# A change to a kernel

A Trainium2 kernel in Tile. Each change is traced through the code before it is run; then its result is given, and at the end why.

## The inputs

From the reference program:

~~~python
kernel_name = 'mk_sandwich_d1_jaxref_r4_36db59'
~~~

The reference program's inputs, by name, type and shape:

~~~text
L0_attn_x: float32 [8, 512, 512]
L0_attn_W_dkv: float32 [512, 128]
L0_attn_b_dkv: float32 [128]
L0_attn_W_dq: float32 [512, 128]
L0_attn_b_dq: float32 [128]
L0_attn_W_uk: float32 [128, 0]
L0_attn_b_uk: float32 [0]
L0_attn_W_uv: float32 [128, 512]
L0_attn_b_uv: float32 [512]
L0_attn_W_uq: float32 [128, 0]
L0_attn_b_uq: float32 [0]
L0_attn_W_qr: float32 [128, 512]
L0_attn_b_qr: float32 [512]
L0_attn_W_kr: float32 [512, 512]
L0_attn_b_kr: float32 [512]
L0_attn_W_o: float32 [512, 512]
L0_attn_b_o: float32 [512]
L0_ffn_SU_ug: float32 [512]
L0_ffn_SU_dp: float32 [2048]
L0_ffn_Wscale_ug: float32 [4096]
L0_ffn_Wscale_dp: float32 [512]
L0_ffn_W_up: float32 [2048, 512]
L0_ffn_W_gate: float32 [2048, 512]
L0_ffn_W_down: float32 [512, 2048]
~~~

## The kernel

This version passes the check below. Parts that the changes do not touch are left out, as marked.

~~~python
import math
from contextlib import ExitStack
import concourse.bass as bass
import concourse.tile as tile
from concourse import mybir
from concourse.bass import ds, ts
from concourse.masks import make_identity
from concourse._compat import with_exitstack
F32 = mybir.dt.float32
BF16 = mybir.dt.bfloat16
I32 = mybir.dt.int32
AF = mybir.ActivationFunctionType
ALU = mybir.AluOpType
AX = mybir.AxisListType
P = 128
NB, S, D = 8, 512, 512
DH, GH = 32, 4
NK = D // P
NT = S // P
INTER = 2048
NI = INTER // P
EPS = 1e-5
QSCALE = 1.0 / math.sqrt(DH)
C_BDKV, C_BDQ, C_BKR, C_BQR = 0, 1, 2, 6
C_SU, C_SUDP, C_WSU, C_WSG, C_BUV, C_END = 10, 14, 30, 46, 62, 66
# ... lines 26 to 45 left out
):
    nc = tc.nc
    PSUM = bass.MemoryType.PSUM
    const = ctx.enter_context(tc.tile_pool(name="const", bufs=1))
    stat = ctx.enter_context(tc.tile_pool(name="stat", bufs=12))
    dram = ctx.enter_context(tc.tile_pool(name="x1", bufs=1, space=bass.MemoryType.DRAM))
    x1d = [dram.tile([S, D], F32, name=f"x1d{b}", tag=f"x1d{b}") for b in range(NB)]
    ident = const.tile([P, P], F32, name="ident")
    make_identity(nc, ident)
    nhalf = const.tile([P, NT], F32, name="nhalf")
    nc.vector.memset(nhalf, -0.5)
    pv = const.tile([P, C_END], F32, name="pv")
    nc.gpsimd.dma_start(out=pv, in_=pvec)
    h128 = const.tile([P, P], F32, name="h128")
    wsdp_bc = const.tile([P, D], F32, name="wsdp_bc")
    su = const.tile([P, NK, 1], F32, name="su")
    wsu = const.tile([P, NI], F32, name="wsu")
    bqs = const.tile([P, NK], F32, name="bqs")
    def scales():
        nc.vector.tensor_scalar_mul(bqs, pv[:, C_BQR : C_BQR + NK], QSCALE)
        nc.vector.tensor_scalar_mul(su[:, :, 0], pv[:, C_SU : C_SU + NK], 1.0 / math.sqrt(D))
        nc.vector.tensor_mul(wsu, pv[:, C_WSU : C_WSU + NI], pv[:, C_SUDP : C_SUDP + NI])
        nc.vector.tensor_scalar_mul(wsu, wsu, 1.0 / math.sqrt(INTER))
    eps = const.tile([P, NT], F32, name="eps")
    nc.vector.memset(eps, EPS)
    zero = const.tile([P, NT], F32, name="zero")
    nc.vector.memset(zero, 0.0)
    qkv = ctx.enter_context(tc.tile_pool(name="a_qkv", bufs=2))
    xpool = ctx.enter_context(tc.tile_pool(name="a_x", bufs=1))
    xt_p = ctx.enter_context(tc.tile_pool(name="a_xt", bufs=2))
    def bn(dst, src, name):
        st = stat.tile([P, 6], F32, tag="st", name=f"st_{name}")
        nc.vector.bn_stats(out=st, in_=src)
        nc.vector.bn_aggr(out=dst, in_=st)
    def inverse_std(mv, n, name):
        rs = stat.tile([P, NT], F32, tag="rs", name=f"rs_{name}")
        nc.vector.tensor_add(rs[:, :n], mv[:, :n, 1], eps[:, :n])
        nc.gpsimd.tensor_tensor(rs[:, :n], rs[:, :n], nhalf[:, :n], ALU.pow)
        return rs
    def shift_of(mv, rs, n, name):
        sh = stat.tile([P, NT], F32, tag="sh", name=f"sh_{name}")
        nc.vector.tensor_mul(sh[:, :n], mv[:, :n, 0], rs[:, :n])
        nc.vector.tensor_sub(sh[:, :n], zero[:, :n], sh[:, :n])
        return sh
    NP = NB // 2
    NH = NI // 2
# ... lines 92 to 95 left out
    wdd = dram.tile([P, NI * D], F32, name="wdd", tag="wdd")
    def load_unit(p, i, what):
        u = units.index((p, i, what))
        pool, tag = (xpool, "x") if u % 3 == 0 else (xt_p, "xT")
        t = pool.tile([P, NT, D], F32, tag=tag, name=f"w_{p}_{i}_{what}")
        w = t.rearrange("p t d -> p (t d)").rearrange("p (s k m) -> p s k m", k=2, m=P)
        wt[p, i, what] = w
        if p > 0:
            nc.sync.dma_start(
                out=w[:, 0:7].rearrange("p s k m -> p (s k m)"), in_=wsd[i, what]
            )
            return
        for h in range(2):
            nc.sync.dma_start(
                out=w[:, 2 * h : 2 * h + 2].rearrange("p s k m -> p (s k) m"),
                in_=wsrc[what][:, ts(i + h * NH, P)].rearrange("(k p) m -> p k m", p=P),
            )
    def combine(i, what):
        w = wt[0, i, what]
        nc.gpsimd.tensor_add(w[:, S1], w[:, S3], w[:, A22])
        nc.gpsimd.tensor_sub(w[:, S3], w[:, A11], w[:, S3])
        nc.gpsimd.tensor_sub(w[:, S2], w[:, S1], w[:, A11])
        nc.gpsimd.tensor_sub(w[:, S4], w[:, A12], w[:, S2])
    def keep_unit(i, what):
        wsd[i, what] = dram.tile([P, 7 * 2 * P], F32, name=f"wsd_{i}_{what}", tag=f"wsd{i}{what}")
        nc.sync.dma_start(
            out=wsd[i, what], in_=wt[0, i, what][:, 0:7].rearrange("p s k m -> p (s k m)")
        )
    rows = [(b, t) for b in range(NB) for t in range(NT)]
    room = {}
    xrow, xflat, xb = {}, {}, {}
    def in_load(j):
        b, t = rows[j]
        xrow[j] = room["xin"](f"xin_{b}_{t}")
        nc.sync.dma_start(out=xrow[j], in_=x1d[b][ts(t, P), :])
    def in_stats(j):
        mv = stat.tile([P, NT, 2], F32, tag="mvf", name=f"mvf_{j}")
        bn(mv[:, 0, :], xrow[j], f"f{j}")
        xrow[j] = xrow[j], mv, inverse_std(mv, 1, f"f{j}")
    def in_norm(j):
        xr_, mv, rs = xrow[j]
        sh = shift_of(mv, rs, 1, f"f{j}")
        nc.scalar.activation(xr_, xr_, AF.Identity, bias=sh[:, 0:1], scale=rs[:, 0:1])
        xrow[j] = xr_
    def in_flip(j):
        ps = room["bank"](f"fxt_{j}").rearrange("p (k q) -> p k q", k=NK)
        for k in range(NK):
            nc.tensor.transpose(ps[:, k, :], xrow[j][:, ts(k, P)], ident)
        xflat[j] = room["flat"](f"xflat_{j}")
        nc.vector.tensor_mul(xflat[j], ps, su.to_broadcast([P, NK, P]))
    def in_had(j):
        b, t = rows[j]
        if t == 0:
            xb[b] = qkv.tile([P, NK, S], F32, tag=("kT", "qT")[b % 2], name=f"xb_{b}")
        ps = room["bank"](f"fxh_{j}").rearrange("p (k q) -> p k q", k=NK)
        nc.tensor.matmul(ps, lhsT=h128, rhs=xflat[j], start=True, stop=True)
        z, a = room["z"](f"xz_{j}"), room["a"](f"xa_{j}")
        nc.scalar.copy(z, ps)
        zv = z.rearrange("p (a t) q -> p a t q", t=2)
        av = a.rearrange("p (a t) q -> p a t q", t=2)
        nc.gpsimd.tensor_add(av[:, :, 0, :], zv[:, :, 0, :], zv[:, :, 1, :])
        nc.gpsimd.tensor_sub(av[:, :, 1, :], zv[:, :, 0, :], zv[:, :, 1, :])
        d = xb[b][:, :, ts(t, P)]
        nc.gpsimd.tensor_add(d[:, 0:2, :], a[:, 0:2, :], a[:, 2:4, :])
        nc.gpsimd.tensor_sub(d[:, 2:4, :], a[:, 0:2, :], a[:, 2:4, :])
    ops = {}
    def operand(p, k):
        b11, b21 = xb[2 * p][:, 0:2], xb[2 * p][:, 2:4]
        b12, b22 = xb[2 * p + 1][:, 0:2], xb[2 * p + 1][:, 2:4]
        if k == 0:
            ops[p] = {"B11": b11, "B21": b21, "B22": b22}
        o = ops[p]
        if k % 2 == 0:
            o["home"] = qkv.tile([P, NT, D], F32, tag="v", name=f"T{k + 1}_{p}")
        o[f"T{k + 1}"] = o["home"][:, 2 * (k % 2) : 2 * (k % 2) + 2]
        a, b = [(b12, b11), (b22, o.get("T1")), (b22, b12), (b21, o.get("T2"))][k]
        nc.vector.tensor_sub(o[f"T{k + 1}"], a, b)
    with ExitStack() as actx:
        wa = actx.enter_context(tc.tile_pool(name="wa", bufs=1))
        row = actx.enter_context(tc.tile_pool(name="a_row", bufs=4))
        cproj = actx.enter_context(tc.tile_pool(name="a_c", bufs=1))
        rp = actx.enter_context(tc.tile_pool(name="a_rope", bufs=3))
        pp = actx.enter_context(tc.tile_pool(name="a_p", bufs=1))
        fo = actx.enter_context(tc.tile_pool(name="a_fold", bufs=1))
        op = actx.enter_context(tc.tile_pool(name="a_o", bufs=2))
        sm = actx.enter_context(tc.tile_pool(name="a_sm", bufs=2))
        ps_s = actx.enter_context(tc.tile_pool(name="ps_s", bufs=3, space=PSUM))
        ps_o = actx.enter_context(tc.tile_pool(name="ps_o", bufs=1, space=PSUM))
        ps_f = actx.enter_context(tc.tile_pool(name="ps_f", bufs=1, space=PSUM))
        rdram = actx.enter_context(
            tc.tile_pool(name="rd", bufs=2, space=bass.MemoryType.DRAM)
# ... lines 187 to 189 left out
        def load_x(b, by=1):
            xs[b] = xpool.tile([P, NT, D], F32, tag="x", name=f"x{b}")
            xv = x[b].rearrange("(c p) d -> p c d", p=P)
            for c in range(0, NT, by):
                nc.sync.dma_start(out=xs[b][:, c : c + by, :], in_=xv[:, c : c + by, :])
        def load_row(b, t):
            xr[b, t] = row.tile([P, D], F32, tag="xr", name=f"xr_{b}_{t}", bufs=2)
            nc.sync.dma_start(out=xr[b, t], in_=x[b, ts(t, P), :])
        load_x(0)
        wdkv_sb = wa.tile([P, NK, P], F32, name="wdkv_sb")
        wdq_sb = wa.tile([P, NK, P], F32, name="wdq_sb")
        wkr_sb = wa.tile([P, NK, D], F32, name="wkr_sb")
        wuv_sb = wa.tile([P, D], F32, name="wuv_sb")
        wqr_sb = wa.tile([P, D], F32, name="wqr_sb")
        wo_sb = wa.tile([P, NK, D], F32, name="wo_sb")
        cs = wa.tile([P, 2, S], F32, name="cs")
# ... lines 206 to 211 left out
        nc.sync.dma_start(out=wo_sb, in_=wo.rearrange("(k p) m -> p k m", p=P))
        nc.sync.dma_start(out=h128, in_=had)
        nc.sync.dma_start(out=wsdp_bc, in_=ws_dp.partition_broadcast(P))
        ident_b = wa.tile([P, P], BF16, name="ident_b")
        ones_b = wa.tile([P, P], BF16, name="ones_b")
        ones_f = wa.tile([P, DH], F32, name="ones_f")
        bo3 = wa.tile([P, D], BF16, name="bo3")
        parts = []
        for i in range(2):
            parts.append(wa.tile([P, NT, GH, DH], BF16, name=f"parts{i}"))
# ... lines 222 to 224 left out
        def bank(wide, name):
            if wide or end:
                return ps_s.tile([P, 2, S], F32, tag="s", name=name)[:, 0, :]
            return ps_f.tile([P, S], F32, tag="f", name=name)
        made = []
        def out_bias_in():
            lin = rp.tile([P, S], F32, tag="lin", name="bo_in")
            nc.sync.dma_start(out=lin, in_=b_o.partition_broadcast(P))
            rep = rp.tile([P, S], F32, tag="rot", name="buv_rep", bufs=2)
            repv = rep.rearrange("p (k q) -> p k q", k=NK)
            for k in range(NK):
                nc.vector.tensor_scalar(
                    repv[:, k, :], ident, 0.0, pv[:, C_BUV + k : C_BUV + k + 1], ALU.mult, ALU.add
                )
            made.append((lin, repv))
        def out_bias():
            lin, repv = made.pop()
            ps = bank(False, "ps_bo")
            for k in range(NK):
                nc.tensor.matmul(
                    ps, lhsT=repv[:, k, :], rhs=wo_sb[:, k, :], start=(k == 0), stop=(k == NK - 1)
                )
            nc.vector.tensor_add(lin, ps, lin)
            hi = rp.tile([P, S], F32, tag="rot", name="bo_hi", bufs=2)
            def upper_row():
                nc.vector.tensor_single_scalar(
                    hi.bitcast(I32), lin.bitcast(I32), -65536, op=ALU.bitwise_and
                )
            upper_row()
            nc.vector.tensor_scalar_mul(bo3, hi, ident[:, 0:1])
            nc.vector.tensor_sub(lin, lin, hi)
            upper_row()
            nc.vector.scalar_tensor_tensor(bo3, hi, ident[:, 1:2], bo3, ALU.mult, ALU.add)
            nc.vector.tensor_sub(lin, lin, hi)
            nc.vector.scalar_tensor_tensor(bo3, lin, ident[:, 2:3], bo3, ALU.mult, ALU.add)
        stats = {}
        def x_stats(b, t):
            if t == 0:
                stats[b] = stat.tile([P, NT, 2], F32, tag="mvx", name=f"mvx_{b}")
            bn(stats[b][:, t, :], xs[b][:, t, :], f"x{b}_{t}")
            if t == NT - 1:
                stats[b] = stats[b], inverse_std(stats[b], NT, f"x{b}")
        def x_shift(b):
            mv, rs = stats[b]
            stats[b] = rs, shift_of(mv, rs, NT, f"x{b}")
        def x_norm(b, t):
            rs, sh = stats[b]
            xn[b, t] = row.tile([P, D], F32, tag="xn", name=f"xn_{b}_{t}", bufs=3)
            nc.scalar.activation(
                xn[b, t], xs[b][:, t, :], AF.Identity, bias=sh[:, t : t + 1], scale=rs[:, t : t + 1]
            )
        def x_flip(b, t, wide=False):
            if t == 0:
                xT[b] = xt_p.tile([P, NK, S], F32, tag="xT", name=f"xT_{b}")
            ps = bank(wide, f"xt_{b}_{t}").rearrange("p (k q) -> p k q", k=NK)
            for k in range(NK):
                nc.tensor.transpose(ps[:, k, :], xn[b, t][:, ts(k, P)], ident)
            def leave():
                nc.scalar.copy(xT[b][:, :, ts(t, P)], ps)
            if wide:
                return leave
            leave()
        def compress(b, what, wide=False):
            w, col = {"ckv": (wdkv_sb, C_BDKV), "cq": (wdq_sb, C_BDQ)}[what]
            ps = bank(wide, f"ps_{what}_{b}")
            for k in range(NK):
                nc.tensor.matmul(
                    ps, lhsT=w[:, k, :], rhs=xT[b][:, k, :], start=(k == 0), stop=(k == NK - 1)
                )
            c = cproj.tile([P, S], F32, tag=what, name=f"{what}_{b}")
            nc.scalar.activation(c, ps, AF.Identity, bias=pv[:, col : col + 1])
            cT[b, what] = c
        def rotate(dst, ps, bias, scale, name, second=None):
            lin = rp.tile([P, S], F32, tag="lin", name=f"lin_{name}")
            nc.scalar.activation(lin, ps, AF.Identity, bias=bias, scale=scale)
            def rest():
                rot = rp.tile([P, S], F32, tag="rot", name=f"rot_{name}", bufs=2)
                nc.vector.stream_shuffle(rot, lin, swap)
                nc.gpsimd.tensor_mul(lin, lin, cs[:, 0, :])
                (second or nc.gpsimd).tensor_mul(rot, rot, cs[:, 1, :])
                nc.gpsimd.tensor_add(dst, lin, rot)
            turns.append(rest)
        turns = []
        def turn():
            while turns:
                turns.pop(0)()
        def key(b, g, wide=False):
            if g == 0:
                kT[b] = qkv.tile([P, NK, S], F32, tag="kT", name=f"kT_{b}")
            ps = bank(wide, f"ps_k_{b}_{g}")
            for k in range(NK):
                nc.tensor.matmul(
                    ps,
                    lhsT=wkr_sb[:, k, ts(g, P)],
                    rhs=xT[b][:, k, :],
                    start=(k == 0),
                    stop=(k == NK - 1),
                )
            rotate(
                kT[b][:, g, :], ps, pv[:, C_BKR + g : C_BKR + g + 1], 1.0, f"k{b}_{g}",
                nc.vector if wide else None,
            )
        def query(b, g, wide=False):
            if g == 0:
                qT[b] = qkv.tile([P, NK, S], F32, tag="qT", name=f"qT_{b}")
            ps = bank(wide, f"ps_q_{b}_{g}")
            nc.tensor.matmul(
                ps, lhsT=wqr_sb[:, ts(g, P)], rhs=cT[b, "cq"], start=True, stop=True
            )
            rotate(
                qT[b][:, g, :], ps, bqs[:, g : g + 1], QSCALE, f"q{b}_{g}",
                nc.vector if wide else None,
            )
        def value(b, t, wide=False):
            if t == 0:
                vv[b] = qkv.tile([P, NT, D], F32, tag="v", name=f"v_{b}")
            ps = bank(wide, f"ps_v_{b}_{t}")
            nc.tensor.matmul(
                ps, lhsT=cT[b, "ckv"][:, ts(t, P)], rhs=wuv_sb, start=True, stop=True
            )
            nc.scalar.copy(vv[b][:, t, :], ps)
        NF = D // 16
        folds = []
        def fold_load(n):
            w = fo.tile([P, NI, NF], F32, tag="w", name=f"fw_{n}")
            nc.sync.dma_start(
                out=w, in_=w_downT[:, ts(n, NF)].rearrange("(c p) m -> p c m", p=P)
            )
            folds.append((n, w))
        def fold(n):
            _, w = folds.pop(0)
            ps = bank(False, f"fd_{n}").rearrange("p (c m) -> p c m", c=NI)
            nc.tensor.matmul(ps, lhsT=h128, rhs=w, start=True, stop=True)
            z = fo.tile([P, NI, NF], F32, tag="z", name=f"fz_{n}")
            a = fo.tile([P, NI, NF], F32, tag="a", name=f"fa_{n}")
            nc.scalar.copy(z, ps)
            def level(src, dst, h):
                sv = src.rearrange("p (a t b) n -> p a t (b n)", t=2, b=h)
                dv = dst.rearrange("p (a t b) n -> p a t (b n)", t=2, b=h)
                nc.vector.tensor_add(dv[:, :, 0, :], sv[:, :, 0, :], sv[:, :, 1, :])
                nc.vector.tensor_sub(dv[:, :, 1, :], sv[:, :, 0, :], sv[:, :, 1, :])
            def keep():
                nc.sync.dma_start(
                    out=wdd.rearrange("p (c m) -> p c m", c=NI)[:, :, ts(n, NF)], in_=w
                )
            levels.extend(
                [
                    lambda: level(z, a, 1),
                    lambda: level(a, z, 2),
                    lambda: level(z, a, 4),
                    lambda: level(a, w, 8),
                    keep,
                ]
            )
        levels = []
        brow, nms, pt, o_ps, o_sb, rec = {}, {}, {}, {}, {}, {}
        NG = NB * NK
        def row_max(n, qc):
            b, g = divmod(n, NK)
            if qc == 0:
                nms[n] = sm.tile([P, NT, GH], F32, tag="nm", name=f"nm_{n}")
            sp = [
                ps_s.tile([P, 2, S], F32, tag="s", name=f"s_{n}_{qc}_{h}") for h in range(2)
            ]
            for j in range(GH):
                rows = slice(j * DH, (j + 1) * DH)
                nc.tensor.matmul(
                    sp[j // 2][:, j % 2, :],
                    lhsT=qT[b][rows, g, ts(qc, P)],
                    rhs=kT[b][rows, g, :],
                    start=True,
                    stop=True,
                )
            for h in range(2):
                nc.vector.tensor_reduce(
                    nms[n][:, qc, 2 * h : 2 * h + 2], sp[h], AX.X, ALU.max, negate=True
                )
        def split(n):
            m, rest = parts[n % 2], nms[n]
            for i in range(2):
                nc.gpsimd.tensor_copy(m[:, :, :, i], rest)
                nc.gpsimd.tensor_sub(rest, rest, m[:, :, :, i])
            nc.gpsimd.tensor_copy(m[:, :, :, 2], rest)
        def bias_rows(n):
            ps = ps_f.tile([P, NT, P], BF16, tag="f", name=f"ps_b_{n}")
            for qc in range(NT):
                nc.tensor.transpose(
                    ps[:, qc, :], parts[n % 2][:, qc].rearrange("p j r -> p (j r)"), ident_b
                )
            brow[n] = sm.tile([P, NT, P], BF16, tag="brow", name=f"brow_{n}")
            nc.scalar.copy(brow[n], ps)
        def scores_t(n, c):
            b, g = divmod(n, NK)
            sp = [
                ps_s.tile([P, 2, S], F32, tag="s", name=f"t_{n}_{c}_{h}") for h in range(2)
            ]
            for j in range(GH):
                rows = slice(j * DH, (j + 1) * DH)
                nc.tensor.matmul(
                    sp[j // 2][:, j % 2, :],
                    lhsT=ones_b[rows, :],
                    rhs=brow[n][rows].rearrange("p t q -> p (t q)"),
                    start=True,
                    stop=False,
                )
            for j in range(GH):
                rows = slice(j * DH, (j + 1) * DH)
                nc.tensor.matmul(
                    sp[j // 2][:, j % 2, :],
                    lhsT=kT[b][rows, g, ts(c, P)],
                    rhs=qT[b][rows, g, :],
                    start=False,
                    stop=True,
                )
            for h in range(2):
                pt[n, c, h] = pp.tile(
                    [P, 2, S], F32, tag=f"p{c % 2}{h}", name=f"p_{n}_{c}_{h}", bufs=3 - c % 2
                )
                nc.scalar.activation(pt[n, c, h], sp[h], AF.Exp)
        def add_up(n, c):
            for j in range(GH):
                into = pt[n, c - 1, j // 2][:, j % 2, :]
                nc.gpsimd.tensor_add(into, into, pt[n, c, j // 2][:, j % 2, :])
        def weigh(n, c):
            b, g = divmod(n, NK)
            if c == 0:
                o_ps[n] = ps_o.tile([P, S], F32, tag="o", name=f"ops_{n}")
            for j in range(GH):
                nc.tensor.matmul(
                    o_ps[n][j * DH : (j + 1) * DH, :],
                    lhsT=vv[b][:, c, ds(g * P + j * DH, DH)],
                    rhs=pt[n, c, j // 2][:, j % 2, :],
                    start=(c == 0),
                    stop=(c == NT - 1),
                )
            if c == NT - 1:
                o_sb[n] = op.tile([P, S], F32, tag="osb", name=f"osb_{n}")
                nc.scalar.copy(o_sb[n], o_ps[n])
        def sums(n):
            ps = ps_f.tile([P, S], F32, tag="f", name=f"l_{n}")
            for c in (0, 2):
                for j in range(GH):
                    nc.tensor.matmul(
                        ps[j * DH : (j + 1) * DH, :],
                        lhsT=ones_f,
                        rhs=pt[n, c, j // 2][:, j % 2, :],
                        start=c == 0,
                        stop=c == 2,
                    )
            rec[n] = op.tile([P, S], F32, tag="rec", name=f"rec_{n}")
            if n == NG - 1:
                nc.vector.reciprocal(rec[n], ps)
                return
            nc.scalar.copy(rec[n], ps)
            lc[n] = sm.tile([P, S // DH], F32, tag="lc", name=f"lc_{n}")
            for j in range(GH):
                rows = slice(j * DH, (j + 1) * DH)
                nc.sync.dma_start(out=lc[n][rows, :], in_=rec[n][j * DH : j * DH + 1, :])
        def invert(n):
            rc = sm.tile([P, S // DH], F32, tag="rc", name=f"rc_{n}")
            nc.vector.reciprocal(rc, lc[n])
            rd = rdram.tile([GH, S], F32, tag="rd", name=f"rd_{n}")
            nc.sync.dma_start(out=rd.rearrange("j (c e) -> (j c) e", c=DH), in_=rc)
            for j in range(GH):
                rows = slice(j * DH, (j + 1) * DH)
                nc.sync.dma_start(out=rec[n][rows, :], in_=rd[j].partition_broadcast(DH))
        lc, oT, ys = {}, {}, {}
        def divide(n):
            b, g = divmod(n, NK)
            if g == 0:
                oT[b] = op.tile([P, NK, S], F32, tag="oT", name=f"oT_{b}", bufs=1)
            nc.vector.tensor_mul(oT[b][:, g, :], o_sb[n], rec[n])
        def out_part(ps, b, qc, k):
            if k == 0:
                nc.tensor.matmul(ps, lhsT=ones_b, rhs=bo3, start=True, stop=False)
            nc.tensor.matmul(
                ps,
                lhsT=oT[b][:, k, ts(qc, P)],
                rhs=wo_sb[:, k, :],
                start=False,
                stop=(k == NK - 1),
            )
        def out_copy(ps, b, qc):
            ys[b, qc] = row.tile([P, D], F32, tag="y", name=f"y_{b}_{qc}")
            nc.scalar.copy(ys[b, qc], ps)
        def out_proj(b, qc):
            ps = bank(False, f"ps_y_{b}_{qc}")
            for k in range(NK):
                out_part(ps, b, qc, k)
            out_copy(ps, b, qc)
        def out_stats(b, qc):
            mv = stat.tile([P, NT, 2], F32, tag="mvy", name=f"mvy_{b}_{qc}")
            bn(mv[:, 0, :], ys[b, qc], f"y{b}_{qc}")
            ys[b, qc] = ys[b, qc], (mv, inverse_std(mv, 1, f"y{b}_{qc}"))
            load_row(b, qc)
        def out_shift(b, qc):
            y, (mv, rs) = ys[b, qc]
            ys[b, qc] = y, rs, shift_of(mv, rs, 1, f"y{b}_{qc}")
        def residual(b, qc):
            y, rs, sh = ys.pop((b, qc))
            nc.scalar.activation(y, y, AF.Identity, bias=sh[:, 0:1], scale=rs[:, 0:1])
            nc.gpsimd.tensor_add(y, xr[b, qc], y)
            ys[b, qc] = y
        def store(b, qc):
            nc.sync.dma_start(out=x1d[b][ts(qc, P), :], in_=ys.pop((b, qc)))
        AHEAD = NT + 2
        awake = stat.tile([P, NT], F32, tag="sh", name="awake")
        nc.scalar.activation(awake, nhalf, AF.Exp)
        mv0, norm0 = [], []
        def first_shift(t):
            norm0[t] = norm0[t], shift_of(mv0[t], norm0[t], 1, f"x0_{t}")
        for t in range(NT):
            mv0.append(stat.tile([P, NT, 2], F32, tag="mvx", name=f"mvx_0_{t}"))
            bn(mv0[t][:, 0, :], xs[0][:, t, :], f"x0_{t}")
            norm0.append(inverse_std(mv0[t], 1, f"x0_{t}"))
            if t > 0:
                first_shift(t - 1)
        first_shift(NT - 1)
        leaves = []
        for t in range(NT):
            xn[0, t] = row.tile([P, D], F32, tag="xn", name=f"xn_0_{t}", bufs=3)
            rs, sh = norm0[t]
            nc.scalar.activation(
                xn[0, t], xs[0][:, t, :], AF.Identity, bias=sh[:, 0:1], scale=rs[:, 0:1]
            )
            if leaves:
                leaves.pop()()
            leaves.append(x_flip(0, t, True))
        leaves.pop()()
        load_x(1, NT)
        scales()
        nc.vector.memset(ones_b, 1.0)
        nc.vector.memset(ones_f, 1.0)
        nc.vector.tensor_copy(ident_b, ident)
        for m in parts:
            nc.vector.memset(m, 0.0)
        compress(0, "cq", True)
        key(0, 0, True)
        turn()
        query(0, 0, True)
        turn()
        compress(0, "ckv", True)
        key(0, 1, True)
        turn()
        query(0, 1, True)
        turn()
        for t in range(NT):
            x_stats(1, t)
        row_max(0, 0)
        value(0, 0)
        x_shift(1)
        row_max(0, 1)
        key(0, 2)
        row_max(0, 2)
        turn()
        query(0, 2)
        row_max(0, 3)
        split(0)
        for t in range(NT - 1):
            x_norm(1, t)
        turn()
        x_flip(1, 0)
        row_max(1, 0)
        row_max(1, 1)
        bias_rows(0)
        BETWEEN = {
            0: (x_flip, 1, 1), 2: (value, 0, 2), 4: (x_flip, 1, 2),
            8: (query, 1, 0), 10: (query, 1, 1), 12: (query, 1, 2),
        }
        BEHIND = {
            0: (value, 0, 1), 1: (key, 0, 3), 2: (query, 0, 3), 3: (value, 0, 3),
            4: (x_flip, 1, 3), 5: (compress, 1, "cq"), 6: (key, 1, 0), 7: (out_proj, -1, 0),
            8: (out_proj, -1, 1), 9: (out_proj, -1, 2), 10: (out_proj, -1, 3),
            11: (key, 1, 1), 12: (compress, 1, "ckv"), 13: (value, 1, 0), 14: (key, 1, 2),
            15: (x_flip, 2, 0),
        }
        OUT = {7: 0, 8: 1, 9: 2, 10: 3}
        def piece(table, b, i):
            if b == 0 and table is BEHIND and i == 7:
                out_bias_in()
            if b == 0 and table is BEHIND and i == 8:
                out_bias()
            if i in table:
                fn, d, what = table[i]
                if 0 <= b + d < NB:
                    fn(b + d, what)
            if table is BETWEEN and i in (6, 14):
                fold(2 * b + (i == 14))
            if b == NB - 1 and (i, table is BEHIND) in ENTRY:
                enter(*ENTRY[i, table is BEHIND])
        places = [
            (0, False), (4, False), (4, True), (5, True), (6, True), (8, False), (10, False),
            (11, True), (12, False), (12, True), (13, True), (14, True), (15, True),
        ]
        ENTRY = {place: divmod(s, 2) for s, place in enumerate(places)}
        room["xin"] = lambda name: row.tile([P, D], F32, tag="xn", name=name, bufs=3)
        room["flat"] = lambda name: rp.tile([P, S], F32, tag="lin", name=name).rearrange(
# ... lines 622 to 624 left out
        room["z"] = lambda name: rp.tile([P, S], F32, tag="rot", name=name, bufs=2).rearrange(
            "p (k q) -> p k q", k=NK
        )
        room["bank"] = lambda name: bank(False, name)
        def enter(j, had):
            if had:
                in_had(j)
                return
            in_flip(j)
            if j + 3 < 2 * NT:
                in_load(j + 3)
            if j + 1 < 2 * NT:
                in_norm(j + 1)
            if j + 2 < 2 * NT:
                in_stats(j + 2)
        def early(b, i):
            if b > 0 and i - 3 in OUT:
                residual(b - 1, OUT[i - 3])
            if b + 2 < NB:
                if 12 <= i < 15:
                    x_norm(b + 2, i - 12)
            if i == 1 and 0 < b + 1 < NB:
                x_norm(b + 1, 3)
        def later(b, i):
            if b > 0 and i - 1 in OUT:
                out_stats(b - 1, OUT[i - 1])
            if b > 0 and i - 2 in OUT:
                out_shift(b - 1, OUT[i - 2])
            if b > 0 and i - 5 in OUT:
                store(b - 1, OUT[i - 5])
            if b + 2 < NB:
                if i == 4:
                    load_x(b + 2, NT)
                elif 7 <= i < 11:
                    x_stats(b + 2, i - 7)
                elif i == 11:
                    x_shift(b + 2)
        for t in range(NG * NT):
            n, c = divmod(t, NT)
            b, i = divmod(t, NK * NT)
            if b == NB - 1 and i == NK * NT - AHEAD + 1:
                end.append(True)
            scores_t(n, c)
            early(b, i)
            turn()
            if c == 0 and n > 1:
                invert(n - 2)
            if c == 3 and n > 1:
                divide(n - 2)
            if t > 0:
                weigh(*divmod(t - 1, NT))
            if c % 2 == 1:
                add_up(n, c)
            if c == 1 and n > 0:
                sums(n - 1)
            elif c == NT - 1:
                if n + 1 < NG:
                    bias_rows(n + 1)
            else:
                piece(BETWEEN, b, i)
            u = t + AHEAD
            if u < NG * NT:
                row_max(*divmod(u, NT))
                if u % NT == NT - 1:
                    split(u // NT)
            turn()
            later(b, i)
            if levels:
                levels.pop(0)()
            if i in (2, 11):
                fold_load(2 * b + (i == 11))
            if b == NB - 2 and i == 13:
                for j in range(3):
                    in_load(j)
            elif b == NB - 2 and i == 14:
                in_stats(0)
            elif b == NB - 2 and i == 15:
                in_norm(0)
                in_stats(1)
            elif b == NB - 1 and 2 <= i < 5:
                load_unit(*units[i - 2])
            elif b == NB - 1 and i == 8:
                combine(*units[0][1:])
            piece(BEHIND, b, i)
            if n == NG - 1 and c == 2:
                invert(NG - 2)
        weigh(NG - 1, NT - 1)
        b = NB - 1
        last = [
            ps_s.tile([P, 2, S], F32, tag="s", name=f"ps_y_{b}_{h}") for h in range(2)
        ]
        last = [last[qc // 2][:, qc % 2, :] for qc in range(NT)]
        while levels:
            levels.pop(0)()
        in_had(6)
        for k in range(NK):
            if k == 1:
                in_flip(7)
            elif k == 2:
                in_had(7)
                divide(NG - 2)
                sums(NG - 1)
                divide(NG - 1)
            for qc in range(NT):
                out_part(last[qc], b, qc, k)
# ... lines 730 to 740 left out
    fw = fctx.enter_context(tc.tile_pool(name="fw", bufs=1, reuse_waits="tile"))
    fs = fctx.enter_context(tc.tile_pool(name="fs", bufs=1, reuse_waits="tile"))
    ps_y = fctx.enter_context(tc.tile_pool(name="ps_y", bufs=1, space=PSUM, reuse_waits="tile"))
    ps_u = fctx.enter_context(tc.tile_pool(name="ps_u", bufs=4, space=PSUM, reuse_waits="tile"))
    def ubank(name):
        return ps_u.tile([P, S], F32, tag="u", name=name)
    room["xin"] = lambda name: fs.tile([P, D], F32, tag="xin", name=name, bufs=3)
    for j in range(2 * NT, 2 * NT + 3):
        in_load(j)
    y0 = [fs.tile([P, D], F32, tag=f"fy{t}", name=f"fy_0_{t}") for t in range(NT)]
    r0 = [fs.tile([P, D], F32, tag=f"xres{t}", name=f"xres_0_{t}") for t in range(2)]
    psy0 = [ps_y.tile([P, D], F32, tag=f"y{t}", name=f"psy_0_{t}") for t in range(NT)]
    ubank("u0")
    wd = fw.tile([P, NI, D], F32, name="wd")
    def wd_load(i):
        for f in (i, i + NH):
            nc.sync.dma_start(out=wd[:, f, :], in_=wdd[:, ts(f, D)])
    room["flat"] = lambda name: fs.tile([P, NK, P], F32, tag="xflat", name=name)
    room["z"] = lambda name: fs.tile([P, NK, P], F32, tag="xz", name=name)
    room["a"] = lambda name: fs.tile([P, NK, P], F32, tag="xa", name=name)
    room["bank"] = ubank
    def product(p, i, what, n, slot, b):
        w, rhs = wt[p, i, what], ops[p][b]
        ps = ubank(f"{what}{n}_{p}_{i}")
        for k in range(2):
            nc.tensor.matmul(
                ps, lhsT=w[:, slot, k, :], rhs=rhs[:, k, :], start=k == 0, stop=k == 1
            )
        return ps
    gs = {}
    waiting = {b: [] for b in range(NB)}
    free = list(range(20))
    turn_of = [0]
    now = [0]
    def seven(p, i, what, filler):
        def temp(n):
            return fs.tile([P, S], F32, tag=n, name=f"{n}{what}_{p}_{i}")
        def use(c, b, half):
            f = i + half * NH
            if what == "g":
                wsg = pv[:, C_WSG + f : C_WSG + f + 1]
                s = fs.tile([P, S], F32, tag="sig", name=f"s_{b}_{f}", bufs=5)
# ... lines 783 to 785 left out
            else:
                home = free.pop(0)
                g = fs.tile([P, S], F32, tag=f"g{home}", name=f"g_{b}_{f}")
                nc.vector.scalar_tensor_tensor(
                    g, c, wsu[:, f : f + 1], gs.pop((b, f)), ALU.mult, ALU.mult
                )
                waiting[b].append((f, g, home, now[0]))
        bA, bB = 2 * p, 2 * p + 1
        m1, m5 = temp("m1"), temp("m5")
# ... lines 795 to 811 left out
    def down():
        b = turn_of[0]
        if b == NB - 1 or not waiting[b] or waiting[b][0][3] >= now[0]:
            return
        f, g, home, _ = waiting[b].pop(0)
        if b not in psy:
            psy[b] = 0, psy0 if b == 0 else [
                ps_y.tile([P, D], F32, tag=f"y{t}", name=f"psy_{b}_{t}") for t in range(NT)
# ... lines 820 to 830 left out
    def finish(b, ps):
        y = y0 if b == 0 else [
            fs.tile([P, D], F32, tag=f"fy{t}", name=f"fy_{b}_{t}") for t in range(NT)
# ... lines 834 to 836 left out
        def norms():
            mv = stat.tile([P, NT, 2], F32, tag="mvo", name=f"mvo_{b}", bufs=2)
            r = []
            for t in range(NT):
                r.append(
                    r0[t] if b == 0 and t < 2
                    else fs.tile([P, D], F32, tag=f"xres{t}", name=f"xres_{b}_{t}")
                )
                nc.sync.dma_start(out=r[t], in_=x1d[b][ts(t, P), :])
                bn(mv[:, t, :], y[t], f"o{b}_{t}")
            rs = inverse_std(mv, NT, f"o{b}")
            def close():
                sh = shift_of(mv, rs, NT, f"o{b}")
                for t in range(NT):
                    nc.scalar.activation(
                        y[t], y[t], AF.Identity, bias=sh[:, t : t + 1], scale=rs[:, t : t + 1]
                    )
                    nc.gpsimd.tensor_add(y[t], r[t], y[t])
                    nc.sync.dma_start(out=out[b, ts(t, P), :], in_=y[t])
            ends.append(close)
        ends.append(norms)
    def proceed():
        if ends:
            ends.pop(0)()
    CUTS = [0, 1, 2, 3, 5, 6, 8, 9, 10, 11, 12, 13, 14, 15, 16, 16, 16]
    FIRST_CUTS = [0, 0, 1, 2, 3, 5, 6, 8, 9, 10, 11, 12, 13, 14, 15, 16, 16]
    first = 2 * NT
    wd_load(0)
    wd_load(1)
    for u, (p, i, what) in enumerate(units):
        slot = u % (2 * NH)
        last = slot == 2 * NH - 1
        cuts = CUTS if p else FIRST_CUTS
        now[0] = u
        if 1 <= u and u + 2 < len(units):
            load_unit(*units[u + 2])
        if p == 0 and u + 1 < 2 * NH:
            combine(*units[u + 1][1:])
        def filler():
            down()
            proceed()
            if u == 0:
                in_stats(first)
                in_norm(first)
                in_stats(first + 1)
            if 0 < u < 4:
                wd_load(2 * u)
                wd_load(2 * u + 1)
            if p + 1 < NP:
                for s in range(cuts[slot], cuts[slot + 1]):
                    j = 2 * NT * (p + 1) + s // 2
                    if s % 2 == 0:
                        in_flip(j)
                        if j + 3 < len(rows):
                            in_load(j + 3)
                        if j + 1 < len(rows):
                            in_norm(j + 1)
                        if j + 2 < len(rows):
                            in_stats(j + 2)
                    else:
                        in_had(j)
                if last:
                    operand(p + 1, 0)
                    operand(p + 1, 1)
        seven(p, i, what, filler)
        if p == 0:
            keep_unit(i, what)
        if last and p + 1 < NP:
            operand(p + 1, 2)
            operand(p + 1, 3)
        down()
    b = NB - 1
    blocks = [(f, g) for f, g, _, _ in waiting[b]]
    def down_rows(ps, t, lo, hi):
        for n in range(lo, hi):
            f, g = blocks[n]
            nc.tensor.matmul(
                ps, lhsT=g[:, ts(t, P)], rhs=wd[:, f, :], start=n == 0, stop=n == NI - 1
            )
    def end_rows(ps, t, eng):
        y = fs.tile([P, D], F32, tag=f"fy{t}", name=f"fy_{b}_{t}")
        nc.vector.tensor_mul(y, ps, wsdp_bc)
        mv = stat.tile([P, NT, 2], F32, tag="mvf", name=f"mvz_{t}")
        bn(mv[:, 0, :], y, f"z{t}")
        rs = inverse_std(mv, 1, f"z{t}")
        sh = shift_of(mv, rs, 1, f"z{t}")
        nc.scalar.activation(y, y, AF.Identity, bias=sh[:, 0:1], scale=rs[:, 0:1])
        eng.tensor_add(y, rest[t], y)
        nc.sync.dma_start(out=out[b, ts(t, P), :], in_=y)
    now[0] = len(units)
    ps = ubank("psz_0")
    down_rows(ps, 0, 0, NI - 2)
# ... lines 929 to 934 left out
    for t in range(NT):
        rest.append(fs.tile([P, D], F32, tag=f"xres{t}", name=f"xres_{b}_{t}"))
        nc.sync.dma_start(out=rest[t], in_=x1d[b][ts(t, P), :])
    for t in range(NT):
        if t + 1 < NT:
            following = ubank(f"psz_{t + 1}")
            down_rows(following, t + 1, 0, NI)
        end_rows(ps, t, nc.vector if t == NT - 1 else nc.gpsimd)
        ps = following
def _rope_table():
    import numpy as np
    inv = np.float32(1.0) / np.float32(10000.0) ** (
        np.arange(0, DH, 2, dtype=np.float32) / np.float32(DH)
    )
    f = np.arange(S, dtype=np.float32)[:, None] * inv[None, :].astype(np.float32)
    emb = np.concatenate([f, f], axis=-1).T.astype(np.float64)
    sign = np.where(np.arange(DH) < DH // 2, -1.0, 1.0)[:, None]
    t = np.stack([np.cos(emb), np.sin(emb) * sign], axis=1).astype(np.float32)
    return np.ascontiguousarray(np.tile(t, (P // DH, 1, 1)))
def _hadamard():
    import numpy as np
    h = np.ones((1, 1), np.float32)
    while h.shape[0] < P:
        h = np.block([[h, h], [h, -h]])
    return np.ascontiguousarray(h.astype(np.float32))
def kernel(**inputs):
# ... lines 961 to 964 left out
    at = lambda n: a["L0_attn_" + n]
# ... lines 966 to 986 left out
    for name, v in given.items():
        v = np.ascontiguousarray(v)
        arrays[f"in_{name}"] = v
        args.append(
            nc.dram_tensor(f"in_{name}", v.shape, mybir.dt.from_np(v.dtype), kind="ExternalInput").ap()
        )
    args.append(nc.dram_tensor("out_0", (NB, S, D), F32, kind="ExternalOutput").ap())
# ... lines 994 to 998 left out
~~~

## The check

Each version is built for the chip and then run in the instruction-level simulator with its race detector on. The run must end, and the outputs must be finite and agree with the reference within bounds. A version can fail by a data race, a semaphore race, a deadlock, NaN or inf, wrong values, a read of memory that it has not written, or a refusal by the build. The simulator fills memory that was never written with NaN and refuses most reads of bytes that still belong to an earlier tile. Tile gives a tile its slot at its first write; tiles of one tag take their slots in the order in which the code first writes them, while other ready work may be reordered; a deadlock over slots is found when the kernel is built. The race detector takes semaphore waits and drains, with what follows from them, as order. Queue order serves between TensorE's matmuls and transposes, except in the row-tile case below; on another engine it does not order a compute instruction's write after an earlier compute instruction's read, whatever the distance. It also counts as data races, when nothing orders them, two engines on one PSUM bank and 32-partition quadrant, reads included; two matmuls from different row tiles of one tiling mode into one bank and quadrant; and two Pool instructions in which different Q7 cores both read or both write the same 16 partitions, the cores being counted from each operand's start partition. A wait on an engine's compute instruction covers its earlier compute instructions. Most reads of SBUF or PSUM bytes last written under another tensor's name are refused, padding included.

## Change 1, to the kernel above

~~~diff
--- before.py
+++ after.py
@@ -132,11 +132,26 @@
         mv = stat.tile([P, NT, 2], F32, tag="mvf", name=f"mvf_{j}")
         bn(mv[:, 0, :], xrow[j], f"f{j}")
         xrow[j] = xrow[j], mv, inverse_std(mv, 1, f"f{j}")
+    def in_shift(j):
+        xr_, mv, rs = xrow[j]
+        xrow[j] = xr_, rs, shift_of(mv, rs, 1, f"f{j}")
     def in_norm(j):
-        xr_, mv, rs = xrow[j]
-        sh = shift_of(mv, rs, 1, f"f{j}")
+        xr_, rs, sh = xrow[j]
         nc.scalar.activation(xr_, xr_, AF.Identity, bias=sh[:, 0:1], scale=rs[:, 0:1])
         xrow[j] = xr_
+    def in_step(j, had, n):
+        if had:
+            in_had(j)
+            if j + 2 < n:
+                in_shift(j + 2)
+            return
+        in_flip(j)
+        if j + 3 < n:
+            in_load(j + 3)
+        if j + 1 < n:
+            in_norm(j + 1)
+        if j + 2 < n:
+            in_stats(j + 2)
     def in_flip(j):
         ps = room["bank"](f"fxt_{j}").rearrange("p (k q) -> p k q", k=NK)
         for k in range(NK):
@@ -226,11 +241,11 @@
             if wide or end:
                 return ps_s.tile([P, 2, S], F32, tag="s", name=name)[:, 0, :]
             return ps_f.tile([P, S], F32, tag="f", name=name)
-        made = []
+        made, small = [], []
         def out_bias_in():
-            lin = rp.tile([P, S], F32, tag="lin", name="bo_in")
+            lin = row.tile([P, S], F32, tag="y", name="bo_in")
             nc.sync.dma_start(out=lin, in_=b_o.partition_broadcast(P))
-            rep = rp.tile([P, S], F32, tag="rot", name="buv_rep", bufs=2)
+            rep = row.tile([P, S], F32, tag="y", name="buv_rep")
             repv = rep.rearrange("p (k q) -> p k q", k=NK)
             for k in range(NK):
                 nc.vector.tensor_scalar(
@@ -245,18 +260,23 @@
                     ps, lhsT=repv[:, k, :], rhs=wo_sb[:, k, :], start=(k == 0), stop=(k == NK - 1)
                 )
             nc.vector.tensor_add(lin, ps, lin)
-            hi = rp.tile([P, S], F32, tag="rot", name="bo_hi", bufs=2)
+            hi = row.tile([P, S], F32, tag="y", name="bo_hi")
             def upper_row():
                 nc.vector.tensor_single_scalar(
                     hi.bitcast(I32), lin.bitcast(I32), -65536, op=ALU.bitwise_and
                 )
-            upper_row()
-            nc.vector.tensor_scalar_mul(bo3, hi, ident[:, 0:1])
-            nc.vector.tensor_sub(lin, lin, hi)
-            upper_row()
-            nc.vector.scalar_tensor_tensor(bo3, hi, ident[:, 1:2], bo3, ALU.mult, ALU.add)
-            nc.vector.tensor_sub(lin, lin, hi)
-            nc.vector.scalar_tensor_tensor(bo3, lin, ident[:, 2:3], bo3, ALU.mult, ALU.add)
+            def keep(src, r):
+                if r == 0:
+                    nc.vector.tensor_scalar_mul(bo3, src, ident[:, 0:1])
+                else:
+                    nc.vector.scalar_tensor_tensor(
+                        bo3, src, ident[:, r : r + 1], bo3, ALU.mult, ALU.add
+                    )
+            for r in range(2):
+                small.append(upper_row)
+                small.append(lambda r=r: keep(hi, r))
+                small.append(lambda: nc.vector.tensor_sub(lin, lin, hi))
+            small.append(lambda: keep(lin, 2))
         stats = {}
         def x_stats(b, t):
             if t == 0:
@@ -445,6 +465,10 @@
             for j in range(GH):
                 into = pt[n, c - 1, j // 2][:, j % 2, :]
                 nc.gpsimd.tensor_add(into, into, pt[n, c, j // 2][:, j % 2, :])
+        def add_pairs(n):
+            for h in range(2):
+                into = pt[n, 2, h]
+                nc.vector.tensor_add(into, into, pt[n, 0, h])
         def weigh(n, c):
             b, g = divmod(n, NK)
             if c == 0:
@@ -460,15 +484,15 @@
             if c == NT - 1:
                 o_sb[n] = op.tile([P, S], F32, tag="osb", name=f"osb_{n}")
                 nc.scalar.copy(o_sb[n], o_ps[n])
-        def sums(n):
+        def sums(n, parts=(2,)):
             ps = ps_f.tile([P, S], F32, tag="f", name=f"l_{n}")
-            for c in (0, 2):
+            for c in parts:
                 for j in range(GH):
                     nc.tensor.matmul(
                         ps[j * DH : (j + 1) * DH, :],
                         lhsT=ones_f,
                         rhs=pt[n, c, j // 2][:, j % 2, :],
-                        start=c == 0,
+                        start=c == parts[0],
                         stop=c == 2,
                     )
             rec[n] = op.tile([P, S], F32, tag="rec", name=f"rec_{n}")
@@ -558,6 +582,9 @@
         nc.vector.tensor_copy(ident_b, ident)
         for m in parts:
             nc.vector.memset(m, 0.0)
+        for t in range(NT):
+            x_stats(1, t)
+        x_shift(1)
         compress(0, "cq", True)
         key(0, 0, True)
         turn()
@@ -568,28 +595,24 @@
         turn()
         query(0, 1, True)
         turn()
-        for t in range(NT):
-            x_stats(1, t)
         row_max(0, 0)
         value(0, 0)
-        x_shift(1)
         row_max(0, 1)
         key(0, 2)
         row_max(0, 2)
-        turn()
         query(0, 2)
         row_max(0, 3)
+        turn()
         split(0)
-        for t in range(NT - 1):
+        for t in range(2):
             x_norm(1, t)
-        turn()
         x_flip(1, 0)
         row_max(1, 0)
         row_max(1, 1)
         bias_rows(0)
         BETWEEN = {
-            0: (x_flip, 1, 1), 2: (value, 0, 2), 4: (x_flip, 1, 2),
-            8: (query, 1, 0), 10: (query, 1, 1), 12: (query, 1, 2),
+            0: (x_flip, 1, 1), 1: (value, 0, 2), 4: (x_flip, 1, 2),
+            8: (query, 1, 0), 9: (query, 1, 1), 12: (query, 1, 2),
         }
         BEHIND = {
             0: (value, 0, 1), 1: (key, 0, 3), 2: (query, 0, 3), 3: (value, 0, 3),
@@ -599,19 +622,21 @@
             15: (x_flip, 2, 0),
         }
         OUT = {7: 0, 8: 1, 9: 2, 10: 3}
+        FOLDS = [3, 8, 13, 18, 24, 29] + [
+            NK * NT * b + i for b in range(2, NB - 1) for i in (5, 13)
+        ]
+        READ = [0] + [max(f + 4, g - 3) for f, g in zip(FOLDS, FOLDS[1:])]
         def piece(table, b, i):
-            if b == 0 and table is BEHIND and i == 7:
-                out_bias_in()
             if b == 0 and table is BEHIND and i == 8:
                 out_bias()
             if i in table:
                 fn, d, what = table[i]
                 if 0 <= b + d < NB:
                     fn(b + d, what)
-            if table is BETWEEN and i in (6, 14):
-                fold(2 * b + (i == 14))
+            if table is BETWEEN and NK * NT * b + i in FOLDS:
+                fold(FOLDS.index(NK * NT * b + i))
             if b == NB - 1 and (i, table is BEHIND) in ENTRY:
-                enter(*ENTRY[i, table is BEHIND])
+                in_step(*ENTRY[i, table is BEHIND], 2 * NT)
         places = [
             (0, False), (4, False), (4, True), (5, True), (6, True), (8, False), (10, False),
             (11, True), (12, False), (12, True), (13, True), (14, True), (15, True),
@@ -626,25 +651,14 @@
             "p (k q) -> p k q", k=NK
         )
         room["bank"] = lambda name: bank(False, name)
-        def enter(j, had):
-            if had:
-                in_had(j)
-                return
-            in_flip(j)
-            if j + 3 < 2 * NT:
-                in_load(j + 3)
-            if j + 1 < 2 * NT:
-                in_norm(j + 1)
-            if j + 2 < 2 * NT:
-                in_stats(j + 2)
         def early(b, i):
             if b > 0 and i - 3 in OUT:
                 residual(b - 1, OUT[i - 3])
             if b + 2 < NB:
-                if 12 <= i < 15:
-                    x_norm(b + 2, i - 12)
-            if i == 1 and 0 < b + 1 < NB:
-                x_norm(b + 1, 3)
+                if i >= 14:
+                    x_norm(b + 2, i - 14)
+            if i < 2 and 0 < b + 1 < NB:
+                x_norm(b + 1, i + 2)
         def later(b, i):
             if b > 0 and i - 1 in OUT:
                 out_stats(b - 1, OUT[i - 1])
@@ -665,42 +679,56 @@
             if b == NB - 1 and i == NK * NT - AHEAD + 1:
                 end.append(True)
             scores_t(n, c)
-            early(b, i)
             turn()
             if c == 0 and n > 1:
                 invert(n - 2)
             if c == 3 and n > 1:
                 divide(n - 2)
+            last_steps = t + AHEAD >= NG * NT
+            if last_steps:
+                piece(BETWEEN, b, i)
             if t > 0:
                 weigh(*divmod(t - 1, NT))
             if c % 2 == 1:
                 add_up(n, c)
-            if c == 1 and n > 0:
+            if n == NG - 1:
+                if c == 1:
+                    sums(n - 1, (0, 2))
+            elif c == 2 and n > 0:
                 sums(n - 1)
-            elif c == NT - 1:
-                if n + 1 < NG:
-                    bias_rows(n + 1)
-            else:
+            if c == NT - 1 and n + 1 < NG:
+                bias_rows(n + 1)
+            if not last_steps:
                 piece(BETWEEN, b, i)
+            early(b, i)
             u = t + AHEAD
             if u < NG * NT:
                 row_max(*divmod(u, NT))
                 if u % NT == NT - 1:
                     split(u // NT)
             turn()
+            if c == 0 and 0 < n < NG - 1:
+                add_pairs(n - 1)
             later(b, i)
+            if b == 0 and i == 6:
+                out_bias_in()
             if levels:
                 levels.pop(0)()
-            if i in (2, 11):
-                fold_load(2 * b + (i == 11))
-            if b == NB - 2 and i == 13:
+            if small:
+                small.pop(0)()
+            if t in READ:
+                fold_load(READ.index(t))
+            if b == NB - 2 and i == 12:
                 for j in range(3):
                     in_load(j)
+            elif b == NB - 2 and i == 13:
+                in_stats(0)
+                in_stats(1)
             elif b == NB - 2 and i == 14:
-                in_stats(0)
+                in_shift(0)
+                in_shift(1)
             elif b == NB - 2 and i == 15:
                 in_norm(0)
-                in_stats(1)
             elif b == NB - 1 and 2 <= i < 5:
                 load_unit(*units[i - 2])
             elif b == NB - 1 and i == 8:
@@ -723,7 +751,7 @@
             elif k == 2:
                 in_had(7)
                 divide(NG - 2)
-                sums(NG - 1)
+                sums(NG - 1, (0, 2))
                 divide(NG - 1)
             for qc in range(NT):
                 out_part(last[qc], b, qc, k)
@@ -877,24 +905,16 @@
             proceed()
             if u == 0:
                 in_stats(first)
+                in_stats(first + 1)
+                in_shift(first)
+                in_shift(first + 1)
                 in_norm(first)
-                in_stats(first + 1)
             if 0 < u < 4:
                 wd_load(2 * u)
                 wd_load(2 * u + 1)
             if p + 1 < NP:
                 for s in range(cuts[slot], cuts[slot + 1]):
-                    j = 2 * NT * (p + 1) + s // 2
-                    if s % 2 == 0:
-                        in_flip(j)
-                        if j + 3 < len(rows):
-                            in_load(j + 3)
-                        if j + 1 < len(rows):
-                            in_norm(j + 1)
-                        if j + 2 < len(rows):
-                            in_stats(j + 2)
-                    else:
-                        in_had(j)
+                    in_step(2 * NT * (p + 1) + s // 2, s % 2, len(rows))
                 if last:
                     operand(p + 1, 0)
                     operand(p + 1, 1)
~~~

### Trace

1. Hunks in order.
- `in_shift` and `in_step` are new; `in_norm` now unpacks `(xr_, rs, sh)`. Touches `xrow`, stat tags `mvf`, `rs`, `sh`.
- `out_bias_in`/`out_bias`: `lin`, `rep`, `hi` move from rp tags `lin`/`rot` to row tag `y` (4 slots); the vector work goes into `small`.
- `add_pairs` is new (VectorE on `pt`); `sums` takes `parts`.
- Prologue: `x_stats(1,*)` and `x_shift(1)` move earlier, one `turn()` goes after `query(0,2)`, and only x1 rows 0 and 1 are normalised.
- BETWEEN keys 2→1 and 10→9; `FOLDS` and `READ` are new.
- `enter` becomes `in_step`; `early` norms move; main loop order changes; `sums` moves to c==2.
- The b = NB-2 preparation moves; the final `sums` takes (0, 2); phase two uses `in_step`.

2. Does every `in_norm` see a shifted tuple? At b=6: i=12 loads 0..2, i=13 stats 0 and 1, i=14 shifts 0 and 1, i=15 norm 0. The 13 places give flip 0 (norm 1, stats 2, load 3), had 0 (shift 2), flip 1 (norm 2, stats 3, load 4), had 1 (shift 3), and so on. Last is s=12, flip 6: it calls norm 7, whose shift came at had 5 and whose stats came at flip 5. `in_had(6)`, `in_flip(7)`, `in_had(7)` follow directly with nothing to shift, since j+2 is at least 8. The chain is complete.

3. Phase two: loads 8..10, stats 8, 9, shifts 8, 9, norm 8. Flip 8 gives norm 9, stats 10, load 11; had 8 gives shift 10. The crossing from pair 1 to pair 2: flip 15 norms 16, shifted at had 14; had 15 shifts 17, given stats at flip 15. At the end, had 29 shifts 31, and flip 30 norms 31. `seven` is partly left out; a second filler call at u=0 would already have unpacked a wrong `xrow` in the old code, so nothing new depends on it.

4. Do `sh` and `rs` outlive 12 buffers? `x_shift(b+2)` at i=11 is last read by `x_norm(...,3)` at the next i=1. Between them come one `out_shift` and, at b=6, two `in_shift`. Far below 12.

5. Tag `xn` has 3 slots. Row order per b: norm 0 at i=14, norm 1 at i=15, flip 0 at BEHIND 15, then flip 1 (BETWEEN 0), norm 2 (early 0), norm 3 (early 1), flip 2 (BETWEEN 4), flip 3 (BEHIND 4). Norm 3 takes row 0's slot, whose transposes are already issued. For b=0, prologue norms 0 and 1 plus `x_norm(1, i+2)` at i=0, 1 cover four rows. At b=6, i=12 the three `in_load` tiles find rows of x7 consumed at i=4. `load_x(b+2)` at i=4 reuses the only `x` slot after the last norm at i=1. Closed.

6. Bias tiles: `out_bias_in` at t=6 writes `lin` by DMA and all four column blocks of `rep` before the matmuls of `out_bias` at t=8. `small` is popped before `piece(BEHIND)`, so its seven entries run at t=9..15: upper, keep hi row 0, sub, upper, keep row 1, sub, keep lin row 2. That is the old order; `r=r` binds the row. `hi` is read before the second `upper_row` rewrites it, in traced order. `bo3` is fully written by `tensor_scalar_mul` at t=10 and first read at t=23. The `y` slots hold lin, rep, hi, then y_0_0; y_0_1 needs a freed slot at t=24, and lin's last reader is traced at t=15. No circular wait.

7. Does `add_pairs` destroy something still needed? For n=1: pt[0,0] gets pt[0,1] at t=1 after `weigh(0,0)`; pt[0,2] gets pt[0,3] at t=3 after `weigh(0,2)`. At t=4 `weigh(0,3)` is issued, then `add_pairs(0)` sets pt[0,2] += pt[0,0]. Both were already weighed. `sums(0)` at t=6 uses parts (2,), start and stop both true: the sum is all four chunks. Operands are SBUF fp32 [128,2,512] starting at partition 0, legal on VectorE with same-quadrant inputs.

8. Slots of `p0h` (3): pt[0,0], pt[0,2], pt[1,0], pt[1,2]. The fourth is first written at t=6 and needs pt[0,0]; its last reader, `add_pairs(0)`, is at t=4. pt[2,0] at t=8 needs pt[0,2], whose reader `sums(0)` is at t=6. At n=31 `add_pairs` is skipped, and `sums(30,(0,2))` runs at c=1, before pt[31,2] at c=2 takes pt[30,0]'s slot. `add_pairs` covers 0..29, `sums` at c==2 covers 0..29, and 30 and 31 use (0,2). Every index once, none twice.

9. `sums` one step later: `lc[n-1]` and `rec[n-1]` appear at n, c=2. `invert(n-2)` at c=0 and `divide(n-2)` at c=3 still follow. rec[n-1] needs the slot of rec[n-3], divided at n-1, c=3. `invert(30)` at n=31, c=2 follows the sum at c=1. Fine.

10. Folds: FOLDS = 3, 8, 13, 18, 24, 29, then 37, 45, ..., 101, 109: six plus ten is 16, matching D/32. READ = 0, 7, 12, 17, 22, 28, 34, 42, ... has 16 entries. Fold 0 at t=3 pushes five levels, popped at t=3..7; `keep` is at t=7 and `fold_load(1)` comes after that pop, so slot `w` is free in traced order. Fold 1 at t=8 finds its tile. Gap 18→24: load at 22, the step of `keep`. Last levels pop at t=113. No fold is lost, since BETWEEN is now called at every c, including t=3.

11. Attention operands: `value(b,2)` at i=1 precedes `weigh(4b,2)` at i=3; `value(b,1)` from BEHIND 0 precedes i=2. `query(b+1,1)` at i=9 allocates no `qT` (qT comes at g=0, i=8) and is needed by `row_max` at i=14. In the prologue `key(0,2)` and `query(0,2)` leave two `lin` tiles pending of three; `turn()` drains both before `row_max(2,0)` at t=2. `rot` has two slots, and both `rest` calls run in order.

12. PSUM: every `bank(False)` user evacuates in the same call: fold by `scalar.copy`, sums by copy or reciprocal. With `ps_f` at one slot, c=2 now has sums then piece, and c=3 bias_rows then fold, in sequence. In the last six steps BETWEEN goes before `weigh`; flips 3 and 4 there use `ps_f` and a `ps_s` slot and are drained by VectorE at once. The `a` room is in left-out lines, unchanged.

13. Moved `early`: `residual(b-1,0)` at i=10 still precedes `later`'s `load_row(b-1,2)` at i=10, so two `xr` slots suffice; store at i=12 follows. `x_stats(1)` in the prologue follows `load_x(1,NT)`. out_proj at i=7..10 still sits between divide at i=7 and the new oT at i=11.

14. Values: the only arithmetic change is the association of the fp32 denominators. Nothing here becomes low precision. The riskiest new access is `add_pairs` rewriting pt[n,2] beside `weigh` and slot reuse; it is closed by `weigh(*divmod(t - 1, NT))` before it, and by the `n == NG - 1` branch that sums before the slot is retaken. No fault found; the forecast is a pass, with residual doubt in left-out lines and slot pressure.

Verdict before the run: it passes the check (chance of passing: 88 in 100).

### Result

The version passed the check. It also gave the right result on a Trainium2 chip.

## Why change 1 passed

A near version deadlocked:

~~~text
DeadlockException: Deadlock detected!
Tile fw_1_679 (needed by I-680, InstDMACopy from kernel.py::370) is waiting for a slot of tag 'w' of pool 'a_fold' (bufs=1); all of that tag's slots are held by fw_0_454.
Tile t_2_0_1_792 (needed by I-795, InstMatmult from kernel.py::443) is waiting for a slot of tag 's' of pool 'ps_s' (bufs=3); all of that tag's slots are held by s_3_1_0_778, s_3_1_1_779, t_2_0_0_791.
If the tiles on a line above must be live at the same time, raise bufs= for their tag or give some of them another tag.
  line 1013, in kernel: with tile.TileContext(nc) as tc:
~~~

From that version to this one:

~~~diff
--- before.py
+++ after.py
@@ -626,4 +626,5 @@
             NK * NT * b + i for b in range(2, NB - 1) for i in (5, 13)
         ]
+        READ = [0] + [max(f + 4, g - 3) for f, g in zip(FOLDS, FOLDS[1:])]
         def piece(table, b, i):
             if b == 0 and table is BEHIND and i == 8:
@@ -714,8 +715,8 @@
             if levels:
                 levels.pop(0)()
-            elif small:
+            if small:
                 small.pop(0)()
-            if t + 3 in FOLDS:
-                fold_load(FOLDS.index(t + 3))
+            if t in READ:
+                fold_load(READ.index(t))
             if b == NB - 2 and i == 12:
                 for j in range(3):
~~~

The tightest place is the single-slot tag `w`. `fold(n)` pops its tile but queues later uses of it. With FOLDS 3, 8, 13, fold 0 at t=3 has its five entries popped at t=3..7: `level(a, w, 8)` at t=6 and `keep` at t=7. READ is 0, 7, 12, 17, 22, 28, 34 and on, from `max(f + 4, g - 3)`. At t=7 `levels.pop(0)()` comes before `fold_load`, so fw_1 is first written after fw_0's last use.

The near version loaded at `t + 3 in FOLDS`, that is t=5, before those two uses. The message shows this: fw_1 waits for the slot that fw_0 holds. The ps_s line (s_3_1_*, t_2_0_*) is likely the same jam reaching the score banks. The deciding rules are that a tile gets its slot at its first write, the code's `bufs=1`, and its `tc.manual_schedule()`, under which each engine issues its instructions in the order in which the kernel wrote them: on `nc.sync` the near version's load of fw_1 stood ahead of fw_0's `keep`.

The same hunk turns `elif small` into `if small`. Otherwise levels at t=8..22 and 24..28 would leave `small` only t=23 before t=29, while `out_proj` reads `bo3` from t=23. The near version had that `elif` too, but its message names no fault of it, so this part is inferred. Now the seven entries run at t=9..15.

The trace in hindsight. The forecast was right. Step 10 decided it: it worked out READ as 0, 7, 12, 17, 22 and saw `fold_load(1)` come after the pop of `keep`. Step 6 closed the second danger, with `small` at t=9..15 and `bo3` first read at t=23.

Step 4 is false: "at b=6, two in_shift". No `x_shift` runs at b=6, since `b + 2 < NB` fails; the one for x7 runs at b=5, i=11 and is last read at b=6, i=1, before the shifts at i=14. Its conclusion stands.

Step 3 leaned on the partly left-out `seven`, and step 12 noted the left-out `a` room. The pass settles both doubts for this version.

To carry over. When loads into a one-slot tag are rescheduled against work queued in a list, list the step at which each queued entry pops, and check that the next tile's first write comes after the last entry that touches the old tile, within the same step too.
